# A change to a kernel

A Trainium2 kernel in raw Bass. Each change is traced through the code before it is run; then its result is given, and at the end why.

## The inputs

From the reference program:

~~~python
kernel_name = 'mk_conv_seq_d4_conv_nchw128_r2_a26876'
~~~

The reference program's inputs, by name, type and shape:

~~~text
x: float32 [4, 64, 32, 32]
L0_conv_w1: float32 [64, 64]
L0_conv_b1: float32 [64]
L0_conv_w2: float32 [64, 64]
L0_conv_b2: float32 [64]
L0_conv_w3: float32 [64, 64]
L0_conv_b3: float32 [64]
L0_conv_wd1: float32 [64, 64]
L0_conv_bd1: float32 [64]
L0_conv_wd2: float32 [64, 64]
L0_conv_bd2: float32 [64]
L0_conv_alpha: float32 []
L1_conv_w1: float32 [64, 64, 3, 3]
L1_conv_alpha1: float32 [1]
L1_conv_gamma1: float32 [64]
L1_conv_beta1: float32 [64]
L1_conv_w2: float32 [64, 64, 3, 3]
L1_conv_alpha2: float32 [1]
L1_conv_gamma2: float32 [64]
L1_conv_beta2: float32 [64]
L2_conv_w1: float32 [64, 64, 3, 3]
L2_conv_w2: float32 [64, 64, 3, 3]
L2_conv_gamma1: float32 [64]
L2_conv_beta1: float32 [64]
L2_conv_mean1: float32 [64]
L2_conv_var1: float32 [64]
L2_conv_gamma2: float32 [64]
L2_conv_beta2: float32 [64]
L2_conv_mean2: float32 [64]
L2_conv_var2: float32 [64]
L3_conv_w1: float32 [16, 64]
L3_conv_g1: float32 [16]
L3_conv_b1: float32 [16]
L3_conv_x_min: float32 [16, 4]
L3_conv_x_max: float32 [16, 4]
L3_conv_y_min: float32 [16, 4]
L3_conv_y_max: float32 [16, 4]
L3_conv_g2: float32 [64]
L3_conv_b2: float32 [64]
~~~

## The kernel

This version passes the check below. Parts that the changes do not touch are left out, as marked.

~~~python
from contextlib import ExitStack
import concourse.bass as bass
from concourse import mybir
F32 = mybir.dt.float32
BF16 = mybir.dt.bfloat16
ALU = mybir.AluOpType
ACT = mybir.ActivationFunctionType
AX = mybir.AxisListType
NB, C, H, W = 4, 64, 32, 32
S2 = W // 2
HW = H * W
HALF = H * S2
JT = HW // 128
RP = H + 2
PAD = RP * S2
OC, BOX = 16, 4
# ... lines 17 to 20 left out
LSQ_G = float((C * C * 9 * QP) ** -0.5)
MEAN_N = NB * HW
(P_B1, P_B2, P_B3, P_BD1, P_BD2, P_ALPHA, P_LA, P_L1G, P_L1B, P_L2G, P_L2B, P_L2M, P_L2V, P_G1, P_BT1,
 P_G2, P_BT2, P_XMAX, P_XMIN, P_YMAX, P_YMIN, P_W1) = (
    0, 1, 2, 3, 4, 5, 6, 8, 10, 12, 14, 16, 18, 20, 21, 22, 38, 54, 118, 182, 246, 310)
P_COLS = 326
K_ID, K_AVG2, K_AVG8, K_AVGQ, K_IR, K_IR1, K_JW, K_JW1, K_MASK = 0, 128, 256, 384, 512, 544, 576, 608, 640
K_COLS = 644
WA_COLS = 512
# ... lines 30 to 36 stand in the diff
        for t in range(JT):
# ... lines 38 to 51 stand in the diff
    with ExitStack() as ctx:
        def sb(name, shape, dt=F32):
            return ctx.enter_context(nc.sbuf_tensor(name, [128] + shape, dt))
        def sem(name):
            return ctx.enter_context(nc.semaphore(name))
        def sems(name, n):
            return [sem(f"{name}{i}") for i in range(n)]
        parm = sb("parm", [P_COLS])
# ... lines 60 to 65 left out
        box_t = sb("box_t", [3, C * H])
        rows_w = sb("rows_w", [OC, BOX * H])
        w1f = sb("w1f", [OC])
        w1p = sb("w1p", [3, OC], BF16)
        wp = sb("wp", [3, 2 * OC], BF16)
# ... lines 71 to 91 left out
        st2 = sb("st2", [OC, 6])
        f1 = [sb(f"f1_{i}", [OC]) for i in range(12)]
        f_avgs = sb("f_avgs", [OC, 6])
        f_vars = sb("f_vars", [OC, 2])
        f_dev = sb("f_dev", [OC, 2])
        f_sq = sb("f_sq", [OC, 2])
        f_a = sb("f_a", [OC])
        f_b = sb("f_b", [OC])
        att = ExitStack()
        def sa(name, shape, dt=F32):
            return att.enter_context(nc.sbuf_tensor(name, [128] + shape, dt))
# ... lines 103 to 110 stand in the diff
        rb = sa("rb", [HW])
        rc = sa("rc", [HW])
        b11 = sa("b11", [2, HW], BF16)
        b22 = sa("b22", [2, HW], BF16)
        b31 = sa("b31", [2, HW], BF16)
        c12 = sa("c12", [2, HW], BF16)
        c13 = sa("c13", [2, HW], BF16)
        d32 = sa("d32", [2, JT, C])
        dz = sa("dz", [4, C])
        probs = sa("probs", [3, HW])
        nmax = sa("nmax", [NB * JT])
        zsum = sa("zsum", [NB * JT])
        rz = sa("rz", [NB * JT])
# ... lines 124 to 130 stand in the diff
        b3b = wr[:, 0:128]
        brow = sa("brow", [C])
        att.close()
        cols_blk = sb("cols_blk", [C, NB, W])
        y2 = sb("y2", [NB, 2, PAD])
        y3 = sb("y3", [NB, 2, PAD])
# ... lines 137 to 141 left out
        hblk = sb("hblk", [OC, 128])
        edge_buf = [rows_w[:].rearrange("q o n -> q (o n)")] + [box_t[:, i, :] for i in range(3)]
        xf, fo, ts = (box_t[:, i, :].rearrange("q (o n) -> q o n", o=OC) for i in range(3))
        ps = ctx.enter_context(nc.psum_tensor("ps", [128, 8, 512], F32))
        def slot(u):
            n = slot_of[u]
            return ps[:, 2 * n:2 * n + 2, :].rearrange("q a n -> q (a n)")
        def blk(y, b, q0=0, q1=128):
            return y[q0:q1, b, 0, S2:S2 + HALF].rearrange("q (r s) -> q r s", s=S2)
        def shadow(y, b, half, skew):
            q0 = 64 * half
            first = 0 if (skew and half) else S2
            v = y[q0:q0 + 64, b, 1, first:first + HALF].rearrange("q (r s) -> q r s", s=S2)
            return (v[:, :, 1:S2], slice(0, S2 - 1)) if half else (v[:, :, 0:S2 - 1], slice(1, S2))
        x_in = sems("x_in", NB)
        x_cast, x_top, x_res, x_mid, x_parts = (sem(n) for n in ("x_cast", "x_top", "x_res", "x_mid", "x_parts"))
        b_hi, b_res, b_mid, b_lo, b_rep = (sem(n) for n in ("b_hi", "b_res", "b_mid", "b_lo", "b_rep"))
# ... lines 159 to 168 stand in the diff
        gen, p1_done, p2_done, p3_done, r_done = (sems(n, 3) for n in (
            "gen", "p1_done", "p2_done", "p3_done", "r_done"))
        conv_done = sems("conv_done", 4)
        wq_ready = sems("wq_ready", 4)
        wq_zero, y1_zero, y2_zero, y3_zero, hblk_zero = (sem(n) for n in (
            "wq_zero", "y1_zero", "y2_zero", "y3_zero", "hblk_zero"))
        tanh_done, wmax_part, wmax_done = sem("tanh_done"), sem("wmax_part"), sem("wmax_done")
        rows_ready, cols_ready, cols_placed = sem("rows_ready"), sem("cols_ready"), sem("cols_placed")
        wp_ready, id_ready = sem("wp_ready"), sem("id_ready")
        ev_var, ev_sqrt, ev_ready = sem("ev_var"), sem("ev_sqrt"), sem("ev_ready")
        bn_mv, bn_avg, bn_var, bn_sqrt, bn_ready = (sems(n, 2) for n in (
            "bn_mv", "bn_avg", "bn_var", "bn_sqrt", "bn_ready"))
        sum_ready = sem("sum_ready")
        q_relu, q_int, q_ready = sem("q_relu"), sem("q_int"), sem("q_ready")
        x15_ready, o_sum, o_clip, xi_ready = sem("x15_ready"), sem("o_sum"), sem("o_clip"), sem("xi_ready")
        h_raw, h_mv, h_avg, h_var, h_vavg, h_ve, h_sqrt, h_ab, h_ready = (sem(n) for n in (
            "h_raw", "h_mv", "h_avg", "h_var", "h_vavg", "h_ve", "h_sqrt", "h_ab", "h_ready"))
        tr_ready, hblk_act, hblk_dve = sem("tr_ready"), sem("hblk_act"), sem("hblk_dve")
        t_ready, ts_act, ts_dve, f_ready = sem("t_ready"), sem("ts_act"), sem("ts_dve"), sem("f_ready")
        xt_ready, xf_ready = sem("xt_ready"), sem("xf_ready")
        f_stat, f_avg, f_sqr, f_vavg, f_ve, f_sqrt, f_bias, f_xb, f_add, f_out = (sem(n) for n in (
            "f_stat", "f_avg", "f_sqr", "f_vavg", "f_ve", "f_sqrt", "f_bias", "f_xb", "f_add", "f_out"))
        chain = sem("dve_chain")
        pchain = sem("pool_chain")
        stored, f_out_dve = sem("stored"), sem("f_out_dve")
        warm = part[0][:, 0, 0, 0:512]
        block = ctx.enter_context(nc.Block())
        @block.sync
        def _(sp):
            sp.dma_start(xd[0:64, 0, :], x[:, 0:HW]).then_inc(x_in[0], 16)
            sp.dma_start(parm[:], par).then_inc(par_in, 16)
            sp.dma_start(consts[:], cst).then_inc(cst_in, 16)
            for b in range(1, NB):
                sp.dma_start(xd[0:64, b, :], x[:, b * HW:(b + 1) * HW]).then_inc(x_in[b], 16)
                sp.dma_start(xd[64:128, b, :], x[:, b * HW:(b + 1) * HW]).then_inc(x_in[b], 16)
# ... lines 204 to 211 left out
        def _(pe):
            mm = nc.tensor.matmul
            pe.wait_ge(warm_zero, 1)
            for _ in range(WARM):
                mm(ps[:, 6, :], warm[:, 0:128], warm, start=True, stop=True)
            def project_first(kind):
                o = slot((kind, 0))
                w0 = 0 if kind == "B" else 128
                for h in range(2):
                    cols = slice(512 * h, 512 * h + 512)
# ... lines 222 to 265 stand in the diff
                    for h in range(2):
                        last = mm(o[:, 512 * h:512 * h + 512], w[:, b % 2, j], m[:, b % 2, 512 * h:512 * h + 512],
                                  start=w is b11, stop=w is b31)
                last.then_inc(s_ready, 1)
            def values(g):
                b, t = divmod(g, JT)
                y = ps[:, 6 + b % 2, :]
# ... lines 273 to 282 stand in the diff
                              start=False, stop=t == JT - 1)
                last.then_inc(pv_done, 1)
# ... lines 285 to 294 stand in the diff
                if kind == "S":
                    scores(n, i)
                    if i >= LAG:
                        values(i - LAG)
                else:
                    project(n, kind, i)
            for g in range(NB * JT - LAG, NB * JT):
                values(g)
            def convolve(k, b):
                bank = ps[:, 4 * (k % 2) + b, :]
# ... lines 305 to 311 left out
                for i in range(nparts):
                    if k < 3:
                        pe.wait_ge((p1_done, p2_done, p3_done)[i][k], b + 1)
                    for j, off in enumerate(offs):
                        last = mm(bank, wq[:, k, j, :], part[i][:, b, int(j >= 3), off:off + HALF],
                                  start=i == 0 and j == 0, stop=i == nparts - 1 and j == len(offs) - 1)
                last.then_inc(conv_done[k], 1)
# ... lines 319 to 329 left out
            pe.wait_ge(wp_ready, 1)
            pe.wait_ge(id_ready, 1)
            def residual(b, s):
                col = xi[:, b, :].rearrange("q (r s) -> q r s", s=S2)[:, :, s]
                pick = ident_bf[:].rearrange("q (p o x) -> q p o x", p=2, x=BOX)
                for x_ in range(BOX):
                    last = mm(ps[32 * x_:32 * x_ + 32, 4 + b, 32 * s:32 * s + 32], col, pick[:, :, :, x_],
                              start=True, stop=True)
                return last
            for b in range(NB):
                pe.wait_ge(xi_ready, b + 1)
                for i in range(3):
                    last = mm(ps[32 * b:32 * b + 32, 0, :], wp[:, i, :], xi[:, b, :], start=i == 0, stop=i == 2)
                if b == NB - 1:
                    last.then_inc(h_raw, 1)
                for s in range(S2):
                    last = residual(b, s)
                last.then_inc(xt_ready, 1)
            pe.wait_ge(h_mv, 1)
            mm(ps[:, 2, 0:2], consts[:, K_AVG8:K_AVG8 + 128], hmv[:], start=True, stop=True).then_inc(h_avg, 1)
            pe.wait_ge(h_var, 1)
            mm(ps[:, 2, 2:3], consts[:, K_AVG8:K_AVG8 + 128], h1[1][:], start=True, stop=True).then_inc(h_vavg, 1)
            pe.wait_ge(h_ready, 1)
            for sq in range(4):
                last = mm(ps[:, 1, 128 * sq:128 * sq + 128], hs[:, 128 * sq:128 * sq + 128], consts[:, K_ID:K_ID + 128], start=True, stop=True)
            last.then_inc(tr_ready, 1)
# ... lines 356 to 360 left out
            def box_rows(g):
                for o in range(4 * g, 4 * g + 4):
                    last = mm(ps[:, 4 + g, 128 * (o % 4):128 * (o % 4) + 128], hblk[:, o, :], rows_w[:, o, :],
                              start=True, stop=True)
                last.then_inc(t_ready, 1)
            def box_columns(g):
                pe.wait_ge(ts_act, g + 1)
                for o in range(4 * g, 4 * g + 4):
                    for x_ in range(BOX):
                        last = mm(ps[32 * x_:32 * x_ + 32, g, 128 * (o % 4):128 * (o % 4) + 128],
                                  ts[:, o, 32 * x_:32 * x_ + 32],
                                  cols_blk[:, BOX * o + x_].rearrange("q b j -> q (b j)"), start=True, stop=True)
                last.then_inc(f_ready, 1)
# ... lines 374 to 380 left out
            box_columns(3)
            pe.wait_ge(f_stat, 1)
            mm(ps[:, 4, 0:96], consts[:, K_AVGQ:K_AVGQ + 128], st2[:].rearrange("q o n -> q (o n)"),
               start=True, stop=True).then_inc(f_avg, 1)
            pe.wait_ge(f_sqr, 1)
            mm(ps[:, 4, 96:128], consts[:, K_AVGQ:K_AVGQ + 128], f_sq[:].rearrange("q o n -> q (o n)"),
# ... lines 387 to 400 stand in the diff
                o = slot((kind, 0))[:, cols]
                if kind == "C":
                    act.wait_ge(biases, 2)
# ... lines 404 to 413 stand in the diff
                run(b11[:, b % 2, :], b32[:], ACT.Copy).then_inc(b_hi, 1)
# ... lines 415 to 420 stand in the diff
                act.wait_ge(act_step, act_after[("C", b)])
                run(c12[0:64, b % 2, :], c32[0:64, :], ACT.Copy).then_inc(c_top, 1)
            def exponentials(g):
                act.wait_ge(max_ready, g + 1)
                if g >= 3:
                    act.wait_ge(pv_done, g - 2)
                run(probs[:, g % 3, :], slot(("S", g)), ACT.Exp, bias=nmax[:, g:g + 1], scale=-1.0,
                    accum_out=zsum[:, g:g + 1]).then_inc(act_step, 1)
            def copies(k, b, y, src, zeroed, skew, func, **kw):
                act.wait_ge(zeroed, 1)
                v = src.rearrange("q (r s) -> q r s", s=S2)
                run(blk(y, b), v, func, **{n: a[:] if hasattr(a, "dtype") else a for n, a in kw.items()})\
                    .then_inc(gen[k], 1)
                for half in range(2):
                    q = slice(64 * half, 64 * half + 64)
                    o, cols = shadow(y, b, half, skew)
                    run(o, v[q, :, cols], func, **{n: a[q] if hasattr(a, "dtype") else a for n, a in kw.items()})\
                        .then_inc(gen[k], 1)
            def first_part(k, b, y):
                act.wait_ge(gen[k], 3 * (b + 1))
                run(part[0][:, b].rearrange("q a n -> q (a n)"), y[:, b].rearrange("q a n -> q (a n)"), ACT.Copy)\
                    .then_inc(p1_done[k], 1)
# ... lines 443 to 472 stand in the diff
                if t == 5 and b >= 1:
                    first_part(0, b - 1, y1)
                if i == NB * JT - 3:
                    act.wait_ge(wconv_in, 16)
                    run(wraw[:, 2:4, 0:512], wraw[:, 2:4, 0:512], ACT.Tanh).then_inc(tanh_done, 1)
            block0_out(NB - 1)
            first_part(0, NB - 1, y1)
            act.wait_ge(ev_var, 1)
            run(ev[1][:], ev[0][:], ACT.Sqrt).then_inc(ev_sqrt, 1)
            act.wait_ge(bn_var[0], 1)
            run(bn[4][:, 0:1], bn[3][:, 0:1], ACT.Sqrt).then_inc(bn_sqrt[0], 1)
            act.wait_ge(bn_ready[0], 1)
            for b in range(NB):
                copies(1, b, y2, ps[:, b, :], y2_zero, False, ACT.Relu, bias=bn_b[:, 0:1], scale=bn_a[:, 0:1])
                first_part(1, b, y2)
            act.wait_ge(cols_ready, 1)
            for b in range(NB):
                run(cols_blk[:, :, b, :], box_t[:, 2, :].rearrange("q (k j) -> q k j", j=W), ACT.Copy,
                    scale=consts[:, K_MASK + b:K_MASK + b + 1]).then_inc(cols_placed, 1)
            act.wait_ge(bn_var[1], 1)
            run(bn[4][:, 1:2], bn[3][:, 1:2], ACT.Sqrt).then_inc(bn_sqrt[1], 1)
# ... lines 494 to 511 left out
            for b in range(NB):
# ... lines 513 to 515 left out
                if b == 2:
                    act.wait_ge(h_ve, 1)
                    run(h1[3][:], h1[2][:], ACT.Sqrt).then_inc(h_sqrt, 1)
# ... lines 519 to 523 left out
            for q in range(2):
                rows = slice(32 * q, 32 * q + 32)
                run(hblk[rows, :, rows], ps[rows, 1, :].rearrange("q (m o) -> q o m", o=OC), ACT.Copy)\
                    .then_inc(hblk_act, 1)
            for g in range(4):
                act.wait_ge(t_ready, g + 1)
                run(ts[:, 4 * g:4 * g + 4, :].rearrange("q o n -> q (o n)"), ps[:, 4 + g, :], ACT.Copy)\
                    .then_inc(ts_act, 1)
            act.wait_ge(f_ve, 1)
            run(f1[4][:], f1[3][:], ACT.Sqrt).then_inc(f_sqrt, 1)
            act.wait_ge(f_bias, 1)
            for o in range(OC):
                if o % 4 < RELU_ACT:
                    act.wait_ge(f_add, o + 1)
                    run(fo[:, o, :], fo[:, o, :], ACT.Relu, bias=f_b[:, o:o + 1]).then_inc(f_out, 1)
        @block.vector
        def _(dve):
            V = nc.vector
            links = [0]
            def link(ins):
                links[0] += 1
                ins.then_inc(chain, 1)
                dve.wait_ge(chain, links[0])
            def rstd(ve, s, work, scale_by, o):
                r, t, u = work
                link(V.reciprocal(r, s))
                link(V.tensor_tensor(t, ve, r, ALU.mult))
                link(V.tensor_tensor(t, t, s, ALU.add))
# ... lines 552 to 575 stand in the diff
                V.tensor_copy(w22[:], wr[:]).then_inc(w_parts, 1)
# ... lines 577 to 605 stand in the diff
                if b >= 2:
                    dve.wait_ge(dz_ready, JT * (b - 1))
                V.tensor_tensor(d32[:, b % 2], slot(("D", b))[:, 0:512].rearrange("q (t c) -> q t c", c=C),
                                brow[:].unsqueeze(1).to_broadcast([128, JT, C]), ALU.add).then_inc(d_done, 1)
            def normalise(g):
                b, t = divmod(g, JT)
                dve.wait_ge(act_step, act_after[("S", g)])
                V.reciprocal(rz[:, g:g + 1], zsum[:, g:g + 1]).then_inc(rz_ready, 1)
# ... lines 614 to 618 left out
                V.tensor_scalar(dz[:, g % 4, :], d32[:, b % 2, t, :], rz[:, g:g + 1], None, ALU.mult)\
                    .then_inc(dz_ready, 1)
            def split_residual(k, b, y):
# ... lines 622 to 624 left out
                V.tensor_tensor(res[:, b % 2, :], y[:, b].rearrange("q a n -> q (a n)"),
                                part[0][:, b].rearrange("q a n -> q (a n)"), ALU.subtract).then_inc(r_done[k], 1)
# ... lines 627 to 629 left out
            def place_b(k, src, nbw):
                for half in range(2):
                    q = slice(64 * half, 64 * half + 64)
# ... lines 633 to 642 left out
            def lsq_weights(k):
# ... lines 644 to 648 left out
                V.tensor_scalar(wq[:, k, 0:3, :], w[:, 0:NA].rearrange("q (a n) -> q a n", n=128), MAGIC, None,
                                ALU.subtract).then_inc(wq_ready[k], 3)
                for o, i in place_b(k, w, 3):
                    V.tensor_scalar(o, i, MAGIC, None, ALU.subtract).then_inc(wq_ready[k], 1)
# ... lines 653 to 656 left out
            def tanh_weights():
                dve.wait_ge(wmax_done, 1)
                link(V.tensor_scalar(wden[:], wmax_all[:], 2.0, None, ALU.mult))
                link(V.reciprocal(wden[:], wden[:]))
                for k in range(2, 4):
# ... lines 662 to 664 left out
                    link(V.tensor_scalar(w, wraw[:, k, 0:n], wden[:, k - 2:k - 1], 0.5, ALU.mult, ALU.add))
                    link(V.tensor_scalar(w, w, LEVELS, MAGIC, ALU.mult, ALU.add))
                    V.tensor_scalar(wq[:, k, 0:3, :], w[:, 0:NA].rearrange("q (a n) -> q a n", n=128), MAGIC,
                                    LEVELS / 2, ALU.subtract, ALU.subtract).then_inc(wq_ready[k], 3)
                    for o, i in place_b(k, w, 2):
                        V.tensor_scalar(o, i, MAGIC, LEVELS / 2, ALU.subtract, ALU.subtract).then_inc(wq_ready[k], 1)
# ... lines 671 to 673 left out
            def clip_edges(i):
                v = edge_buf[i]
                dve.wait_ge(edge_sum, i + 1)
                V.tensor_scalar(v, v, 0.0, 1.0, ALU.max, ALU.min).then_inc(edge_clip, 1)
            def zero_borders(y, skew, zeroed):
                steps = [y[:, :, :, 0:S2], y[:, :, :, PAD - S2:PAD]]
                v = y[:, :, 1, :].rearrange("q b (r s) -> q b r s", s=S2)
                steps += [v[0:64, :, :, S2 - 1], v[64:128, :, :, 0]]
                if skew:
                    steps.append(v[64:128, :, RP - 2, :])
                for v in steps[:-1]:
# ... lines 685 to 698 stand in the diff
                if kind != "S":
                    continue
                b, t = divmod(i, JT)
                dve.wait_ge(s_ready, i + 1)
# ... lines 703 to 721 stand in the diff
                        split_residual(0, b - 1, y1)
                    elif t == 7:
                        split_second(0, b - 1)
                if i == JT:
                    lsq_scales()
                if i == 2 * JT:
                    lsq_weights(0)
                if i == NB * JT - 5:
                    clip_edges(0)
                if i == NB * JT - 4:
                    clip_edges(1)
            normalise(NB * JT - 1)
# ... lines 734 to 740 left out
            dve.wait_ge(pv_done, NB * JT)
            zero_borders(y2, False, y2_zero)
            eg, eb, em, evv = (parm[:, p:p + 2] for p in (P_L2G, P_L2B, P_L2M, P_L2V))
            V.tensor_scalar(ev[0][:], evv, EPS, None, ALU.add).then_inc(ev_var, 1)
            dve.wait_ge(ev_sqrt, 1)
            rstd(ev[0][:], ev[1][:], (ev[2][:], ev[3][:], ev[4][:]), eg, ev[5][:])
            link(V.tensor_tensor(ev[6][:], em, ev[5][:], ALU.mult))
# ... lines 748 to 750 left out
            V.tensor_scalar(ev_scale[:, 1:2], ev[5][:, 1:2], 2.0 / LEVELS, None, ALU.mult).then_inc(ev_ready, 1)
# ... lines 752 to 755 left out
            def normalisation(k):
# ... lines 757 to 763 left out
                V.tensor_scalar(bn[3][:, c], bn[6][:, c], bn[0][:, c], EPS, ALU.mult, ALU.add).then_inc(bn_var[k], 1)
# ... lines 765 to 767 left out
                V.scalar_tensor_tensor(bn_b[:, c], bn[5][:, c], bn_a[:, c], parm[:, P_L1B + k:P_L1B + k + 1],
                                       ALU.mult, ALU.add).then_inc(bn_ready[k], 1)
# ... lines 770 to 785 left out
            def add_residual(b):
                if b >= 2:
                    dve.wait_ge(gen[2], 3 * (b - 1))
                V.scalar_tensor_tensor(tmp[:, b % 2, :].rearrange("q (r s) -> q r s", s=S2),
                                       ps[:, 4 + b, :].rearrange("q (r s) -> q r s", s=S2), bn_a[:, 1:2],
                                       blk(y1, b), ALU.mult, ALU.add).then_inc(sum_ready, 1)
            def round_inner(b):
                v = tmp[:, b % 2, :]
                dve.wait_ge(q_relu, b + 1)
                V.tensor_scalar(v, v, LEVELS, MAGIC, ALU.min, ALU.add).then_inc(q_int, 1)
                dve.wait_ge(q_int, b + 1)
                v = v.rearrange("q (r s) -> q r s", s=S2)
                V.tensor_scalar(blk(part[0], b), v, MAGIC, None, ALU.subtract).then_inc(q_ready, 1)
                for half in range(2):
                    q = slice(64 * half, 64 * half + 64)
                    o, cols = shadow(part[0], b, half, True)
                    V.tensor_scalar(o, v[q, :, cols], MAGIC, None, ALU.subtract).then_inc(q_ready, 1)
            def outer(b):
# ... lines 804 to 808 left out
                V.tensor_scalar(xi[:, b, :], v, MAGIC, MAGIC, ALU.add, ALU.subtract).then_inc(xi_ready, 1)
# ... lines 810 to 836 left out
            V.scalar_tensor_tensor(h1[1][:], h1[0][:], h1[0][:], hmv[:, 1:2], ALU.mult, ALU.add).then_inc(h_var, 1)
            dve.wait_ge(h_vavg, 1)
            V.tensor_scalar(h1[2][:], ps[:, 2, 2:3], LEVELS ** -2, EPS, ALU.mult, ALU.add).then_inc(h_ve, 1)
# ... lines 840 to 849 left out
            for o in range(OC):
                if o % 4 == 0:
                    dve.wait_ge(f_ready, o // 4 + 1)
                last = V.bn_stats(st2[:, o, :], ps[:, o // 4, 128 * (o % 4):128 * (o % 4) + 128])
            last.then_inc(f_stat, 1)
# ... lines 855 to 862 left out
            V.tensor_tensor(f_sq[:], f_dev[:], f_dev[:], ALU.mult).then_inc(f_sqr, 1)
# ... lines 864 to 866 left out
            link(V.scalar_tensor_tensor(f1[5][:], f1[1][:], 1.0 / 64, f1[2][:], ALU.mult, ALU.add))
            V.tensor_scalar(f1[3][:], f1[5][:], EPS, None, ALU.add).then_inc(f_ve, 1)
            dve.wait_ge(f_sqrt, 1)
            rstd(f1[3][:], f1[4][:], (f1[6][:], f1[7][:], f1[8][:]), parm[:, P_G2:P_G2 + OC], f_a[:])
            link(V.tensor_tensor(f1[9][:], mean[:], f_a[:], ALU.mult))
            V.tensor_tensor(f_b[:], parm[:, P_BT2:P_BT2 + OC], f1[9][:], ALU.subtract).then_inc(f_bias, 1)
            dve.wait_ge(f_bias, 1)
            for o in range(OC):
                V.scalar_tensor_tensor(fo[:, o, :], ps[:, o // 4, 128 * (o % 4):128 * (o % 4) + 128], f_a[:, o:o + 1],
                                       xf[:, o, :], ALU.mult, ALU.add).then_inc(f_add, 1)
                if o % 4 >= RELU_ACT:
                    dve.wait_ge(f_add, o + 1)
                    V.tensor_scalar(fo[:, o, :], fo[:, o, :], f_b[:, o:o + 1], 0.0, ALU.add, ALU.max)\
                        .then_inc(f_out_dve, 1)
        @block.gpsimd
        def _(pool):
            G = nc.gpsimd
            links = [0]
            def link(ins):
                links[0] += 1
                ins.then_inc(pchain, 1)
                pool.wait_ge(pchain, links[0])
            G.memset(wq[:], 0.0).then_inc(wq_zero, 1)
            pool.wait_ge(wq_zero, 1)
            G.memset(y1[:], 0.0).then_inc(y1_zero, 1)
            pool.wait_ge(y1_zero, 1)
# ... lines 893 to 939 stand in the diff
                                part[1][:, b].rearrange("q a n -> q (a n)"), ALU.subtract)\
                    .then_inc(p3_done[k], 1)
                pool.wait_ge(p3_done[k], b + 1)
            def edge(i, offset, table):
                G.tensor_tensor(edge_buf[i].rearrange("q (k j) -> q k j", j=W),
                                parm[:, offset:offset + C].unsqueeze(2).to_broadcast([128, C, W]),
# ... lines 946 to 967 stand in the diff
            edge(3, P_YMIN, K_JW)
            third_part(0, 2)
            third_part(0, 3)
            pool.wait_ge(wmax_part, 1)
            G.partition_all_reduce(wmax_all[:], wmax[:], 128, bass.bass_isa.ReduceOp.max).then_inc(wmax_done, 1)
            pool.wait_ge(wmax_done, 1)
            pool.wait_ge(edge_clip, 2)
            G.tensor_tensor(edge_buf[0], edge_buf[0], edge_buf[1], ALU.subtract).then_inc(rows_ready, 1)
            pool.wait_ge(rows_ready, 1)
            pool.wait_ge(edge_clip, 4)
            G.tensor_tensor(edge_buf[3], edge_buf[2], edge_buf[3], ALU.subtract).then_inc(cols_ready, 1)
            pool.wait_ge(cols_ready, 1)
            pool.wait_ge(y2_zero, 1)
            G.memset(hblk[:], 0.0).then_inc(hblk_zero, 1)
            pool.wait_ge(hblk_zero, 1)
            for k in (1, 2):
                for b in range(NB):
                    third_part(k, b)
# ... lines 986 to 1002 left out
def kernel(**inputs):
# ... lines 1004 to 1011 left out
    wa = np.concatenate([twice(twice(l0["w1"].T), 1), twice(twice(l0["w2"].T), 1), twice(twice(l0["w3"]), 1),
# ... lines 1013 to 1026 left out
    cols = [column(a["L0_conv_" + n], 2) for n in ("b1", "b2", "b3", "bd1", "bd2")]
# ... lines 1028 to 1039 left out
    args = [nc.dram_tensor(n, v.shape, mybir.dt.from_np(v.dtype), kind="ExternalInput").ap() for n, v in sent.items()]
    args.append(nc.dram_tensor("out", (128, OC * 128), F32, kind="ExternalOutput").ap())
# ... lines 1042 to 1045 left out
~~~

## The check

Each version is built for the chip and then run in the instruction-level simulator with its race detector on. The run must end, and the outputs must be finite and agree with the reference within bounds. A version can fail by a data race, a semaphore race, a deadlock, NaN or inf, wrong values, a read of memory that it has not written, or a refusal by the build. The simulator fills memory that was never written with NaN and refuses most reads of bytes that still belong to an earlier tile.

## Change 1, to the kernel above

~~~diff
--- before.py
+++ after.py
@@ -30,7 +30,11 @@
 NA, NBW = 384, 192
 WARM = 6
 RELU_ACT = 3
+DIRECT = 4
+B_AFTER, D_AFTER = 1, 5
 LAG = 2
+def c_after(b):
+    return DIRECT - 1 if b == 0 else 2
 def attention_uses():
     uses = [("C", 0), ("B", 0)]
     for b in range(NB):
@@ -38,14 +42,14 @@
             uses.append(("S", b * JT + t))
             if b == 0 and t == 0:
                 uses.append(("D", 0))
-            if b + 1 < NB and t in (1, 2, 4):
-                uses.append(({1: "B", 2: "C", 4: "D"}[t], b + 1))
+            if b + 1 < NB and t in (B_AFTER, c_after(b), D_AFTER):
+                uses.append(({B_AFTER: "B", c_after(b): "C", D_AFTER: "D"}[t], b + 1))
     return uses
 def build(nc, x, wa, wconv, par, cst, out):
     uses = attention_uses()
     by_act, by_dve = [], []
-    for kind, _ in uses:
-        by_act.append((by_act[-1] if by_act else 0) + (kind != "D"))
+    for n, (kind, _) in enumerate(uses):
+        by_act.append((by_act[-1] if by_act else 0) + (kind != "D" and n >= 2))
         by_dve.append((by_dve[-1] if by_dve else 0) + (kind == "D"))
     act_after = {u: by_act[n] for n, u in enumerate(uses)}
     slot_of = {u: n % 3 for n, u in enumerate(uses)}
@@ -103,8 +107,9 @@
         wraw = sa("wraw", [4, NA + NBW])
         wtmp = sa("wtmp", [2, NA + NBW])
         xd = sa("xd", [NB, HW])
-        x12 = sa("x12", [NB, HW], BF16)
-        x13 = sa("x13", [NB, HW], BF16)
+        x12 = sa("x12", [NB - 1, HW], BF16)
+        x13 = sa("x13", [NB - 1, HW], BF16)
+        bhalf = sa("bhalf", [128 * DIRECT])
         rx = sa("rx", [HW])
         b32 = sa("b32", [HW])
         c32 = sa("c32", [HW])
@@ -124,7 +129,7 @@
         wsrc = sa("wsrc", [WA_COLS - 256])
         wsp = sa("wsp", [384])
         wr = sa("wr", [384])
-        whalf = sa("whalf", [256])
+        whalf = sa("whalf", [384])
         w11 = sa("w11", [384], BF16)
         w22 = sa("w22", [384], BF16)
         w31 = sa("w31", [384], BF16)
@@ -159,10 +164,9 @@
         c_hi, c_top, c_res, c_mid, c_lo = (sem(n) for n in ("c_hi", "c_top", "c_res", "c_mid", "c_lo"))
         par_in, wa_in, cst_in, wconv_in = (sem(n) for n in ("par_in", "wa_in", "cst_in", "wconv_in"))
         w_sum, w_fold, w_parts, biases = (sem(n) for n in ("w_sum", "w_fold", "w_parts", "biases"))
-        warm_zero, w_half, first_ready, first_act, b_half = (sem(n) for n in (
-            "warm_zero", "w_half", "first_ready", "first_act", "b_half"))
-        c_half, edge_sum, edge_clip = sem("c_half"), sem("edge_sum"), sem("edge_clip")
-        first_act2 = sem("first_act2")
+        warm_zero, w_half, first_ready, first_act, bhalf_ready = (sem(n) for n in (
+            "warm_zero", "w_half", "first_ready", "first_act", "bhalf_ready"))
+        wsrc_in, edge_sum, edge_clip = sem("wsrc_in"), sem("edge_sum"), sem("edge_clip")
         act_step, d_done = sem("act_step"), sem("d_done")
         bc_ready, d_ready, s_ready = sem("bc_ready"), sem("d_ready"), sem("s_ready")
         max_ready, rz_ready, dz_ready, pv_done = sem("max_ready"), sem("rz_ready"), sem("dz_ready"), sem("pv_done")
@@ -222,44 +226,56 @@
                     mm(o[:, cols], whalf[:, w0:w0 + 128], xd[:, 0, cols], start=True, stop=True).then_inc(first_ready, 1)
             def wait_slot(n):
                 if n >= 3:
-                    if uses[n - 3][0] == "D":
+                    if n < 5:
+                        pe.wait_ge(first_act, 2 * (n - 2))
+                    elif uses[n - 3][0] == "D":
                         pe.wait_ge(d_done, by_dve[n - 3])
                     else:
                         pe.wait_ge(act_step, by_act[n - 3])
             def project(n, kind, b):
-                if kind == "B" or b == 0:
-                    pe.wait_ge(x_top, b + 1)
-                    pe.wait_ge(x_parts, b + 1)
+                if kind == "B":
+                    pe.wait_ge(x_top, b)
+                    pe.wait_ge(x_parts, b)
                     pe.wait_ge(w_parts, 4)
                 wait_slot(n)
                 o = slot((kind, b))
                 if kind == "D":
+                    if b == 0:
+                        pe.wait_ge(w_half, 3)
                     for t in range(JT):
                         cols = slice(128 * t, 128 * t + 128)
-                        mm(o[:, 64 * t:64 * t + 64], x12[:, b, cols], w11[:, 320:384], start=True, stop=False)
-                        mm(o[:, 64 * t:64 * t + 64], x12[:, b, cols], w22[:, 320:384], start=False, stop=False)
-                        last = mm(o[:, 64 * t:64 * t + 64], x13[:, b, cols], w31[:, 320:384], start=False, stop=True)
+                        v = o[:, 64 * t:64 * t + 64]
+                        if b == 0:
+                            last = mm(v, xd[:, 0, cols], whalf[:, 320:384], start=True, stop=True)
+                            continue
+                        mm(v, x12[:, b - 1, cols], w11[:, 320:384], start=True, stop=False)
+                        mm(v, x12[:, b - 1, cols], w22[:, 320:384], start=False, stop=False)
+                        last = mm(v, x13[:, b - 1, cols], w31[:, 320:384], start=False, stop=True)
                     last.then_inc(d_ready, 1)
                     return
                 w0 = 0 if kind == "B" else 128
                 for h in range(2):
                     cols = slice(512 * h, 512 * h + 512)
-                    mm(o[:, cols], w11[:, w0:w0 + 128], x12[:, b, cols], start=True, stop=False)
-                    mm(o[:, cols], w22[:, w0:w0 + 128], x12[:, b, cols], start=False, stop=False)
-                    last = mm(o[:, cols], w31[:, w0:w0 + 128], x13[:, b, cols], start=False, stop=True)
+                    mm(o[:, cols], w11[:, w0:w0 + 128], x12[:, b - 1, cols], start=True, stop=False)
+                    mm(o[:, cols], w22[:, w0:w0 + 128], x12[:, b - 1, cols], start=False, stop=False)
+                    last = mm(o[:, cols], w31[:, w0:w0 + 128], x13[:, b - 1, cols], start=False, stop=True)
                 last.then_inc(bc_ready, 1)
             def scores(n, g):
                 b, t = divmod(g, JT)
                 if g == 0:
-                    pe.wait_ge(act_step, 2)
-                    pe.wait_ge(c_half, 2)
-                    pe.wait_ge(b_half, 1)
-                elif g == JT // 2:
-                    pe.wait_ge(b_half, 2)
-                elif t == 0:
-                    for s in (b_hi, b_mid, b_lo, b_rep, c_top, c_mid, c_lo):
-                        pe.wait_ge(s, b)
+                    pe.wait_ge(first_act, 2)
+                    pe.wait_ge(bhalf_ready, 1)
+                elif g == DIRECT or t == 0:
+                    for s in (b_hi, b_mid, b_lo, b_rep, c_top, c_hi, c_mid, c_lo):
+                        pe.wait_ge(s, b + 1)
                 wait_slot(n)
+                if g < DIRECT:
+                    for h in range(2):
+                        cols = slice(512 * h, 512 * h + 512)
+                        last = mm(slot(("S", g))[:, cols], bhalf[:, 128 * g:128 * g + 128], c32[:, cols],
+                                  start=True, stop=True)
+                    last.then_inc(s_ready, 1)
+                    return
                 o = slot(("S", g))
                 j = slice(128 * t, 128 * t + 128)
                 for w, m in ((b11, c12), (b22, c12), (b31, c13)):
@@ -273,10 +289,12 @@
                 if t == 0:
                     if b >= 2:
                         pe.wait_ge(gen[0], 3 * (b - 1))
-                    for w, m in ((w11, x12), (w22, x12), (w31, x13)):
+                    terms = [(w, m[:, b - 1, :]) for w, m in ((w11, x12), (w22, x12), (w31, x13))] if b else \
+                        [(whalf, xd[:, 0, :])]
+                    for n, (w, m) in enumerate(terms):
                         for p in range(2):
-                            mm(y[64 * p:64 * p + 64, :], w[:, 256:320], m[:, b, 512 * p:512 * p + 512],
-                               start=w is w11, stop=False)
+                            mm(y[64 * p:64 * p + 64, :], w[:, 256:320], m[:, 512 * p:512 * p + 512],
+                               start=n == 0, stop=False)
                 pe.wait_ge(dz_ready, g + 1)
                 for p in range(2):
                     last = mm(y[64 * p:64 * p + 64, :], dz[:, g % 4, :], probs[:, g % 3, 512 * p:512 * p + 512],
@@ -285,10 +303,10 @@
             pe.wait_ge(x_in[0], 32)
             pe.wait_ge(w_half, 1)
             project_first("C")
+            project_first("B")
             pe.wait_ge(w_sum, 2)
             mm(ps[:, 7, 0:64], wsrc[0:64, 0:128], wsp[0:64, 256:320], start=True, stop=True)
-            mm(ps[:, 7, 64:128], b3b[0:64], wsp[0:64, 256:320], start=True, stop=True).then_inc(w_fold, 1)
-            project_first("B")
+            mm(ps[:, 7, 64:128], b3b[0:64, :], wsp[0:64, 256:320], start=True, stop=True).then_inc(w_fold, 1)
             for n, (kind, i) in enumerate(uses):
                 if n < 2:
                     continue
@@ -387,14 +405,14 @@
                start=True, stop=True).then_inc(f_vavg, 1)
         @block.scalar
         def _(act):
+            act.dma_start(wsp[:, 0:256], wa[:, 0:256]).then_inc(wa_in, 16)
             act.dma_start(xd[64:128, 0, :], x[:, 0:HW]).then_inc(x_in[0], 16)
-            act.dma_start(wsp[:, 0:256], wa[:, 0:256]).then_inc(wa_in, 16)
-            act.dma_start(wsrc[:], wa[:, 256:512]).then_inc(wa_in, 16)
+            act.dma_start(wsrc[:], wa[:, 256:512]).then_inc(wsrc_in, 16)
             def run(o, i, f, **kw):
                 return nc.scalar.activation(o, i, f, **kw)
             def x_first(b):
                 act.wait_ge(x_in[b], 32)
-                run(x13[:, b, :], xd[:, b, :], ACT.Copy).then_inc(x_cast, 1)
+                run(x13[:, b - 1, :], xd[:, b, :], ACT.Copy).then_inc(x_cast, 1)
             def first_out(kind, h):
                 cols = slice(512 * h, 512 * h + 512)
                 act.wait_ge(first_ready, 1 + h + 2 * (kind == "B"))
@@ -404,10 +422,8 @@
                     run(c32[:, cols], o, ACT.Identity, bias=nb2[:], scale=-1.0).then_inc(first_act, 1)
                 else:
                     run(b32[:, cols], o, ACT.Identity, bias=parm[:, P_B1:P_B1 + 1]).then_inc(first_act, 1)
-                    act.wait_ge(first_act, 3 + h)
-                    run(b11[:, 0, cols], b32[:, cols], ACT.Copy).then_inc(first_act2, 1)
             def b_out(b):
-                act.wait_ge(par_in, 16)
+                act.wait_ge(b_res, b)
                 act.wait_ge(bc_ready, 2 * b - 1)
                 run(b32[:], slot(("B", b)), ACT.Identity, bias=parm[:, P_B1:P_B1 + 1]).then_inc(act_step, 1)
                 act.wait_ge(act_step, act_after[("B", b)])
@@ -415,6 +431,7 @@
             def b_repeat(b):
                 run(b31[64:128, b % 2, :], b32[64:128, :], ACT.Copy).then_inc(b_rep, 1)
             def c_out(b):
+                act.wait_ge(c_res, b)
                 act.wait_ge(bc_ready, 2 * b)
                 run(c32[:], slot(("C", b)), ACT.Identity, bias=nb2[:], scale=-1.0).then_inc(act_step, 1)
             def c_repeat(b):
@@ -443,30 +460,32 @@
             def block0_out(b):
                 act.wait_ge(pv_done, JT * (b + 1))
                 copies(0, b, y1, ps[:, 6 + b % 2, :], y1_zero, False, ACT.Identity, bias=bd[:, 0:1])
+            act.wait_ge(warm_zero, 1)
+            run(zsum[:, 0:1], warm[:, 0:1], ACT.Exp)
             act.wait_ge(par_in, 16)
             first_out("C", 0)
             first_out("C", 1)
-            act.wait_ge(first_act, 2)
-            run(c12[0:64, 0, :], c32[0:64, :], ACT.Copy).then_inc(act_step, 1)
             first_out("B", 0)
             first_out("B", 1)
-            run(b31[64:128, 0, :], b32[64:128, :], ACT.Copy).then_inc(act_step, 1)
-            x_first(0)
+            act.wait_ge(first_act, 4)
+            run(c12[0:64, 0, :], c32[0:64, :], ACT.Copy).then_inc(c_top, 1)
+            run(b11[:, 0, :], b32[:], ACT.Copy).then_inc(b_hi, 1)
             x_first(1)
+            run(b31[64:128, 0, :], b32[64:128, :], ACT.Copy).then_inc(b_rep, 1)
             for kind, i in uses:
                 if kind != "S":
                     continue
                 b, t = divmod(i, JT)
-                if t == 0 and b + 2 < NB:
+                if t == (3 if b == 0 else 0) and b + 2 < NB:
                     x_first(b + 2)
                 exponentials(i)
                 if b + 1 < NB:
-                    if t == 1:
+                    if t == B_AFTER:
                         b_out(b + 1)
-                    elif t == 2:
+                    if t == c_after(b):
                         c_out(b + 1)
                         b_repeat(b + 1)
-                    elif t == 3:
+                    if t == c_after(b) + 1:
                         c_repeat(b + 1)
                 if t == 4 and b >= 1:
                     block0_out(b - 1)
@@ -552,24 +571,28 @@
                 link(V.reciprocal(u, t))
                 link(V.scalar_tensor_tensor(o, u, 2.0, scale_by, ALU.mult, ALU.mult))
             V.memset(warm, 0.0).then_inc(warm_zero, 1)
-            dve.wait_ge(wa_in, 32)
-            V.tensor_scalar(whalf[:], wsp[:, 0:256], 0.5, None, ALU.mult).then_inc(w_half, 1)
-            V.tensor_tensor(wsp[:, 256:320], wsrc[:, 128:192], wsrc[:, 192:256], ALU.add).then_inc(w_sum, 1)
+            dve.wait_ge(wa_in, 16)
+            V.tensor_scalar(whalf[:, 0:256], wsp[:, 0:256], 0.5, None, ALU.mult).then_inc(w_half, 1)
             dve.wait_ge(par_in, 16)
             V.tensor_scalar(nb2[:], parm[:, P_B2:P_B2 + 1], -1.0, None, ALU.mult).then_inc(biases, 1)
             V.tensor_tensor(bd[:], parm[:, P_BD1:P_BD1 + 1], parm[:, P_BD2:P_BD2 + 1], ALU.add).then_inc(biases, 1)
             V.tensor_copy(b3b, parm[:, P_B3:P_B3 + 1].to_broadcast([128, 128])).then_inc(w_sum, 1)
+            dve.wait_ge(wsrc_in, 16)
+            V.tensor_tensor(wsp[:, 256:320], wsrc[:, 128:192], wsrc[:, 192:256], ALU.add).then_inc(w_sum, 1)
+            dve.wait_ge(w_sum, 2)
+            V.tensor_scalar(whalf[:, 256:320], wsp[:, 256:320], 0.5, None, ALU.mult).then_inc(w_half, 1)
             def x_top_copy(b):
                 dve.wait_ge(x_in[b], 32)
-                V.tensor_copy(x12[0:64, b, :], xd[0:64, b, :]).then_inc(x_top, 1)
+                V.tensor_copy(x12[0:64, b - 1, :], xd[0:64, b, :]).then_inc(x_top, 1)
             def x_middle(b):
-                dve.wait_ge(x_res, b + 1)
-                V.tensor_copy(x12[64:128, b, :], rx[64:128, :]).then_inc(x_mid, 1)
+                dve.wait_ge(x_res, b)
+                V.tensor_copy(x12[64:128, b - 1, :], rx[64:128, :]).then_inc(x_mid, 1)
             def weight_parts():
                 dve.wait_ge(w_fold, 1)
                 alpha = parm[:, P_ALPHA:P_ALPHA + 1]
                 link(V.tensor_scalar(wsp[:, 320:384], ps[:, 7, 0:64], alpha, None, ALU.mult))
                 link(V.tensor_scalar(brow[:], ps[:, 7, 64:128], alpha, None, ALU.mult))
+                V.tensor_scalar(whalf[:, 320:384], wsp[:, 320:384], 0.5, None, ALU.mult).then_inc(w_half, 1)
                 V.tensor_copy(w11[:], wsp[:]).then_inc(w_parts, 1)
                 dve.wait_ge(w_parts, 1)
                 link(V.tensor_tensor(wr[:], wsp[:], w11[:], ALU.subtract))
@@ -577,29 +600,17 @@
                 dve.wait_ge(w_parts, 2)
                 V.tensor_tensor(w31[0:64, :], wr[0:64, :], w22[0:64, :], ALU.subtract).then_inc(w_parts, 1)
                 V.tensor_copy(w31[64:128, :], wsp[64:128, :]).then_inc(w_parts, 1)
-            def c_split_first(h):
-                cols = slice(512 * h, 512 * h + 512)
-                low = slice(64, 128)
-                dve.wait_ge(first_act, 1 + h)
-                link(V.tensor_copy(c13[:, 0, cols], c32[:, cols]))
-                link(V.tensor_tensor(rc[low, cols], c32[low, cols], c13[low, 0, cols], ALU.subtract))
-                link(V.tensor_copy(c12[low, 0, cols], rc[low, cols]))
-                V.tensor_tensor(c13[low, 0, cols], rc[low, cols], c12[low, 0, cols], ALU.subtract).then_inc(c_half, 1)
-            def b_split_first(h):
-                cols = slice(512 * h, 512 * h + 512)
-                dve.wait_ge(first_act2, 1 + h)
-                link(V.tensor_tensor(rb[:, cols], b32[:, cols], b11[:, 0, cols], ALU.subtract))
-                link(V.tensor_copy(b22[:, 0, cols], rb[:, cols]))
-                V.tensor_tensor(b31[0:64, 0, cols], rb[0:64, cols], b22[0:64, 0, cols], ALU.subtract)\
-                    .then_inc(b_half, 1)
             def b_middle(b):
-                dve.wait_ge(b_res, b)
+                dve.wait_ge(b_res, b + 1)
                 V.tensor_copy(b22[:, b % 2, :], rb[:]).then_inc(b_mid, 1)
             def c_first(b):
-                dve.wait_ge(act_step, act_after[("C", b)])
+                if b:
+                    dve.wait_ge(act_step, act_after[("C", b)])
+                else:
+                    dve.wait_ge(first_act, 2)
                 V.tensor_copy(c13[:, b % 2, :], c32[:]).then_inc(c_hi, 1)
             def c_middle(b):
-                dve.wait_ge(c_res, b)
+                dve.wait_ge(c_res, b + 1)
                 V.tensor_copy(c12[64:128, b % 2, :], rc[64:128, :]).then_inc(c_mid, 1)
             def d_out(b):
                 dve.wait_ge(d_ready, b + 1)
@@ -685,14 +696,14 @@
                     link(V.memset(v, 0.0))
                 V.memset(steps[-1], 0.0).then_inc(zeroed, 1)
                 dve.wait_ge(zeroed, 1)
-            x_top_copy(0)
-            c_split_first(0)
-            c_split_first(1)
-            b_split_first(0)
-            b_split_first(1)
+            def half_of_b():
+                dve.wait_ge(first_act, 3)
+                V.tensor_scalar(bhalf[:], b32[:, 0:128 * DIRECT], 0.5, None, ALU.mult).then_inc(bhalf_ready, 1)
+            x_top_copy(1)
+            half_of_b()
+            c_first(0)
             weight_parts()
-            x_middle(0)
-            x_top_copy(1)
+            x_middle(1)
             for kind, i in uses:
                 if kind == "D":
                     d_out(i)
@@ -703,19 +714,21 @@
                 V.tensor_reduce(nmax[:, i:i + 1], slot(("S", i)), AX.X, ALU.min).then_inc(max_ready, 1)
                 if i >= 1:
                     normalise(i - 1)
-                if i == 0:
-                    x_middle(1)
+                if i == 1:
+                    b_middle(0)
+                if i == 3:
+                    c_middle(0)
                 if b + 1 < NB:
-                    if t == 3:
+                    if t == c_after(b) + 1:
                         c_first(b + 1)
-                    elif t == 4:
+                    if t == (3 if b == 0 else 4):
                         b_middle(b + 1)
-                    elif t == 5:
+                    if t == c_after(b) + 3:
                         c_middle(b + 1)
                 if b + 2 < NB:
                     if t == 1:
                         x_top_copy(b + 2)
-                    elif t == 2:
+                    elif t == (6 if b == 0 else 3):
                         x_middle(b + 2)
                 if b >= 1:
                     if t == 6:
@@ -893,47 +906,35 @@
             pool.wait_ge(cst_in, 16)
             G.tensor_copy(ident_bf[:], consts[:, K_ID:K_ID + 128]).then_inc(id_ready, 1)
             pool.wait_ge(id_ready, 1)
-            pool.wait_ge(par_in, 16)
-            w1 = parm[:, P_W1:P_W1 + OC]
-            link(G.memset(wp[:], 0.0))
-            link(G.tensor_copy(w1p[:, 0, :], w1))
-            link(G.tensor_tensor(w1f[:], w1, w1p[:, 0, :], ALU.subtract))
-            link(G.tensor_copy(w1p[:, 1, :], w1f[:]))
-            link(G.tensor_tensor(w1p[:, 2, :], w1f[:], w1p[:, 1, :], ALU.subtract))
-            link(G.tensor_copy(wp[0:64, :, 0:OC], w1p[0:64]))
-            G.tensor_copy(wp[64:128, :, OC:2 * OC], w1p[64:128]).then_inc(wp_ready, 1)
-            pool.wait_ge(wp_ready, 1)
             def x_residual(b):
-                if b:
-                    pool.wait_ge(x_parts, b)
-                pool.wait_ge(x_cast, b + 1)
-                G.tensor_tensor(rx[64:128, :], xd[64:128, b, :], x13[64:128, b, :], ALU.subtract)\
+                pool.wait_ge(x_cast, b)
+                G.tensor_tensor(rx[64:128, :], xd[64:128, b, :], x13[64:128, b - 1, :], ALU.subtract)\
                     .then_inc(x_res, 1)
-                pool.wait_ge(x_res, b + 1)
+                pool.wait_ge(x_res, b)
             def x_third(b):
-                pool.wait_ge(x_mid, b + 1)
-                G.tensor_tensor(x13[64:128, b, :], rx[64:128, :], x12[64:128, b, :], ALU.subtract)\
+                pool.wait_ge(x_mid, b)
+                G.tensor_tensor(x13[64:128, b - 1, :], rx[64:128, :], x12[64:128, b - 1, :], ALU.subtract)\
                     .then_inc(x_parts, 1)
-                pool.wait_ge(x_parts, b + 1)
+                pool.wait_ge(x_parts, b)
             def b_residual(b):
-                pool.wait_ge(b_hi, b)
+                pool.wait_ge(b_hi, b + 1)
                 G.tensor_tensor(rb[:], b32[:], b11[:, b % 2, :], ALU.subtract).then_inc(b_res, 1)
-                pool.wait_ge(b_res, b)
+                pool.wait_ge(b_res, b + 1)
             def b_third(b):
-                pool.wait_ge(b_mid, b)
+                pool.wait_ge(b_mid, b + 1)
                 G.tensor_tensor(b31[0:64, b % 2, :], rb[0:64, :], b22[0:64, b % 2, :], ALU.subtract)\
                     .then_inc(b_lo, 1)
-                pool.wait_ge(b_lo, b)
+                pool.wait_ge(b_lo, b + 1)
             def c_residual(b):
-                pool.wait_ge(c_hi, b)
+                pool.wait_ge(c_hi, b + 1)
                 G.tensor_tensor(rc[64:128, :], c32[64:128, :], c13[64:128, b % 2, :], ALU.subtract)\
                     .then_inc(c_res, 1)
-                pool.wait_ge(c_res, b)
+                pool.wait_ge(c_res, b + 1)
             def c_third(b):
-                pool.wait_ge(c_mid, b)
+                pool.wait_ge(c_mid, b + 1)
                 G.tensor_tensor(c13[64:128, b % 2, :], rc[64:128, :], c12[64:128, b % 2, :], ALU.subtract)\
                     .then_inc(c_lo, 1)
-                pool.wait_ge(c_lo, b)
+                pool.wait_ge(c_lo, b + 1)
             def third_part(k, b):
                 pool.wait_ge(p2_done[k], b + 1)
                 G.tensor_tensor(part[2][:, b].rearrange("q a n -> q (a n)"), res[:, b % 2, :],
@@ -946,22 +947,40 @@
                                 consts[:, table:table + W].unsqueeze(1).to_broadcast([128, C, W]), ALU.add)\
                     .then_inc(edge_sum, 1)
                 pool.wait_ge(edge_sum, i + 1)
-            x_residual(0)
-            x_third(0)
             x_residual(1)
+            b_residual(0)
             x_third(1)
-            for b in range(NB - 1):
-                if b + 2 < NB:
-                    x_residual(b + 2)
-                    b_residual(b + 1)
-                    x_third(b + 2)
-                else:
-                    b_residual(b + 1)
-                b_third(b + 1)
-                c_residual(b + 1)
-                c_third(b + 1)
-                if b >= 1:
-                    third_part(0, b - 1)
+            b_third(0)
+            c_residual(0)
+            c_third(0)
+            pool.wait_ge(par_in, 16)
+            w1 = parm[:, P_W1:P_W1 + OC]
+            link(G.memset(wp[:], 0.0))
+            link(G.tensor_copy(w1p[:, 0, :], w1))
+            link(G.tensor_tensor(w1f[:], w1, w1p[:, 0, :], ALU.subtract))
+            link(G.tensor_copy(w1p[:, 1, :], w1f[:]))
+            link(G.tensor_tensor(w1p[:, 2, :], w1f[:], w1p[:, 1, :], ALU.subtract))
+            link(G.tensor_copy(wp[0:64, :, 0:OC], w1p[0:64]))
+            G.tensor_copy(wp[64:128, :, OC:2 * OC], w1p[64:128]).then_inc(wp_ready, 1)
+            pool.wait_ge(wp_ready, 1)
+            b_residual(1)
+            b_third(1)
+            x_residual(2)
+            c_residual(1)
+            c_third(1)
+            x_third(2)
+            x_residual(3)
+            b_residual(2)
+            x_third(3)
+            b_third(2)
+            c_residual(2)
+            c_third(2)
+            third_part(0, 0)
+            b_residual(3)
+            b_third(3)
+            c_residual(3)
+            c_third(3)
+            third_part(0, 1)
             edge(0, P_XMAX, K_IR1)
             edge(1, P_XMIN, K_IR)
             edge(2, P_YMAX, K_JW1)
~~~

### Trace

1. Hunks in order.
- Constants `DIRECT`, `B_AFTER`, `D_AFTER` and `c_after` are added, and the order of `uses` moves. `by_act` now skips C0 and B0.
- `x12` and `x13` lose one image, `bhalf` is added, and `whalf` grows to 384 columns.
- Semaphores `b_half`, `c_half` and `first_act2` go. `bhalf_ready` and `wsrc_in` come.
- PE: D0, S0 to S3 and the first product of `values(0)` run in fp32 from `whalf`, `xd`, `bhalf` and `c32`. `wait_slot` gets a case for n < 5, and B's first projection moves before the fold.
- ACT: the weight DMA goes first, with a dummy Exp into `zsum[:, 0:1]`. Image 0's splits signal `c_top`, `b_hi` and `b_rep`, and new `b_res` and `c_res` waits appear.
- DVE: weight halves are split, and image 0's middle parts go to i = 1 and i = 3.
- Pool: indices shift, image 0's residuals are added, the `wp` work moves later, and the loop is unrolled.

2. The order of `uses`. Running it gives 0 C0, 1 B0, 2 S0, 3 D0, 4 S1, 5 B1, 6 S2, 7 S3, 8 C1, 9 S4, 10 S5, 11 D1, 12 S6, 13 S7, 14 S8, 15 S9, 16 B2, 17 S10, 18 C2. `by_act` is 0, 0, 1, 1, 2, 3, 4, 5, 6, 7. ACT issues exp0, exp1, `b_out(1)`, exp2, exp3, `c_out(1)`, exp4, so `act_step` reads 1 to 7 in the same order. For b = 1 it is exp8, exp9, B2, exp10, C2, which matches. The old increments for image 0 moved to other semaphores, so the count has no offset.

3. Slot reuse. n = 3 is D0 in slot 0, over C0: `pe.wait_ge(first_act, 2 * (n - 2))` is 2, both halves of C read. n = 4 is S1 in slot 1, over B0: value 4. n = 5 is B1 over S0: `act_step` 1. n = 6 is S2 over D0: `d_done` 1. n = 8 is C1 over B1: `act_step` 3. n = 11 is D1 over C1: 6. The fold uses bank 7, and `weight_parts` reads it before `w_parts` 4, which PE awaits at B1, long before `values(8)` writes bank 7. No bank is shared unordered.

4. Direct scores. `bhalf` reads `b32[:, 0:512]` after `first_act` 3, and those are exactly the columns of B's half 0. 128·4 = 512 covers g = 0 to 3. PE waits `first_act` 2 for `c32` and `bhalf_ready` 1. Rows are held twice, so half of B summed over 128 rows gives the sum over 64. Both operands are fp32 and each output is 512 columns, one bank. Correct values.

5. Can `c_out(1)` overwrite `c32` while S3 reads it? ACT issues it after exp3, which needs `max_ready` 4, hence `s_ready` 4. DVE's `c_first(0)` and Pool's `c_residual(0)` also read it: `act.wait_ge(c_res, b)` with b = 1 covers both through `c_hi`. For `b32`, `b_res` 1 covers Pool, and `half_of_b` is covered through S0 and exp0.

6. `whalf` parts. `w_half` goes 1 (columns 0:256), 2 (256:320, after `w_sum` 2), 3 (320:384, after a `link` on `wsp`). `project_first` needs 1. D0 waits 3, and `values(0)` comes later on PE at S2, so its read of 256:320 is covered as well. `values(0)` starts with `start=n == 0` for each 64-partition half in separate quadrants, then accumulates. `wsp[:, 320:384]` has both row halves, since the stationary `wsrc[0:64, 0:128]` has 128 columns. `b3b` lives in `wr`, which is rewritten only after `w_fold`.

7. DMA counts. `wa_in` now gets one DMA and is awaited at 16. `wsrc` has its own semaphore, awaited before the sum. `x_in[0]` still gets 32 from two DMAs and is awaited at the full count. The Trainium skill's DMA page says only the full count shows landing, and each wait here is for a full count.

8. Image 0's bf16 parts. S4 waits `b_hi, b_mid, b_lo, b_rep, c_top, c_hi, c_mid, c_lo` at 1. Pool runs `x_residual(1)`, `b_residual(0)`, `x_third(1)`, `b_third(0)`, `c_residual(0)`, `c_third(0)`. `b_mid` 1 comes at DVE i = 1 and `c_mid` 1 at i = 3. Of PE's work, DVE i = 3 needs nothing past S3, issued before S4. `b_middle(1)`, also at i = 3, comes after `c_middle(0)` and needs `b_res` 2. Pool reaches that after `c_third(0)` and the `wp` block, with `b_hi` 2 from `b_out(1)`. No cycle.

9. Could B1 stall? It needs `x_parts` 1: `x_first(1)` on ACT, `x_residual(1)`, `x_middle(1)` before the DVE loop, `x_third(1)`. Pool's `b_residual(0)` needs `b_hi` 1, which ACT issues before `x_first(1)`. `weight_parts` needs `w_fold`, which PE reaches without DVE loop work. It proceeds.

10. Middle trips. Pool: `b_residual(1)`, `b_third(1)` (i = 3), `x_residual(2)` (`x_first(2)` before exp3), `c_residual(1)` (`c_first(1)` at i = 4, after `act_step` 6), `c_third(1)` (i = 6), `x_third(2)` (i = 6, after `c_middle(1)`). S8 needs all at 2, and B2 needs `x_parts` 2: both met. Then `x_residual(3)` (before exp8), `b_residual(2)` (ACT, i = 9), `x_third(3)` (i = 11), `b_third(2)` (12), `c_third(2)` (13), `third_part(0, 0)` (i = 15).

11. Last trips. `b_residual(3)` follows exp17, `b_third(3)` i = 20, `c_third(3)` i = 21, `third_part(0, 1)` i = 23. Edges 0 and 1 precede the clips at i = 27 and 28, and `third_part(0, 2)` stands after all four edges. D2 follows S13 with `dz_ready` 8 already met.

12. Buffer reuse. `rx`, `rb` and `rc` are rewritten by Pool only after the matching `_third`, which waited for the DVE reader. `b11[:, 0]` is rewritten in `b_out(2)` after exp9, so S4 to S7 have read it, and `b_res` 2 covers Pool. `c13[:, 0]` is rewritten at i = 11, also after its readers. `x12` and `x13` are indexed b − 1, 0 to 2, never reused.

13. Dummy Exp. It reads `warm` after `warm_zero`. `zsum[:, 0:1]` is written again by exp0 on the same ACT queue, a strict FIFO by the Trainium skill's page on TensorE queues. FIFO order alone would not prove completion, but exp0 also lies behind semaphores raised by later ACT work (`first_act` 4). DVE reads only after `act_step` 1.

14. Space and overlay. −4096 + 2048 + 512 bytes is smaller than before. `cols_blk` stays over `wraw`, `wtmp`, `xd` and the start of `x12`. `y2` now covers the rest of `x12`, `x13`, `bhalf`, `rx` and part of `b32`. DVE zeroes its borders after `pv_done` 32, when all these have been read. `y3` and later tenants have their writers partly left out; the shifted tenants under them are dead by `pv_done` 32 too.

15. Moved `wp` block: it waits `par_in` itself, and PE reads `wp` after `wp_ready`. The removed semaphores have no printed use left.

16. Weighing. No fault was found. The riskiest new access is PE's read of `c32` in S3 against `c_out(1)`, closed by `act.wait_ge(max_ready, g + 1)` in exp3. The longest wait chain, at S4 and i = 3, resolves. The residual risk lies in left-out lines. The forecast is that the check will be passed.

Verdict before the run: it passes the check (chance of passing: 88 in 100).

### Result

The version passed the check.

## Why change 1 passed

A near version failed with a data race:

~~~text
RaceCondition: Single-core race (core 0)
WRITE(b32) without proper synchronization with prior op READ(b32) which is Pool instruction #13, but this WRITE is only synchronized with Pool instructions through #11.
Prior Instruction I-2265 :  PL TensorTensor wait:S[b_hi]>=1 out=[dt.float32@rb_set:[[1024, 128], [1, 1024]]] in=[dt.float32@b32_set:[[1024, 128], [1, 1024]], dt.bfloat16@b11_set:[[2048, 128], [1, 1024]]] op=AluOpType.subtract  update:S[b_res]++1
[cut]
~~~

From that version to this one (the hunks that bear on the fault; 4 others are left out):

~~~diff
--- before.py
+++ after.py
@@ -424,4 +424,5 @@
                     run(b32[:, cols], o, ACT.Identity, bias=parm[:, P_B1:P_B1 + 1]).then_inc(first_act, 1)
             def b_out(b):
+                act.wait_ge(b_res, b)
                 act.wait_ge(bc_ready, 2 * b - 1)
                 run(b32[:], slot(("B", b)), ACT.Identity, bias=parm[:, P_B1:P_B1 + 1]).then_inc(act_step, 1)
@@ -431,4 +432,5 @@
                 run(b31[64:128, b % 2, :], b32[64:128, :], ACT.Copy).then_inc(b_rep, 1)
             def c_out(b):
+                act.wait_ge(c_res, b)
                 act.wait_ge(bc_ready, 2 * b)
                 run(c32[:], slot(("C", b)), ACT.Identity, bias=nb2[:], scale=-1.0).then_inc(act_step, 1)
@@ -947,9 +949,9 @@
                 pool.wait_ge(edge_sum, i + 1)
             x_residual(1)
+            b_residual(0)
+            x_third(1)
+            b_third(0)
             c_residual(0)
-            x_third(1)
             c_third(0)
-            b_residual(0)
-            b_third(0)
             pool.wait_ge(par_in, 16)
             w1 = parm[:, P_W1:P_W1 + OC]
~~~

The weak place is `b_out(1)`, which rewrites `b32` right after exp1, three score steps before S4 makes PE wait for image 0's bf16 parts. Pool now reads `b32` in `b_residual(0)`. Before the change, `b_split_first` did that on DVE ahead of the first `max_ready`, so the wait in `exponentials` protected it.

Here `act.wait_ge(b_res, b)` with b = 1 holds the write until that read has completed. Pool's order is a second guard: `b_residual(0)` and its own wait on `b_res` stand before `x_third(1)`, and B1 waits for `x_parts` 1.

The near version had neither guard. Its Pool order was `x_third(1)`, `c_third(0)`, `b_residual(0)`. The message names the `b32` read with `b_hi>=1` as Pool #13 and the write as ordered only through #11. Number 11 is likely `x_third(1)`, reached through `x_parts`, B1 and `bc_ready`.

`c32` has the same shape: `c_residual(0)` follows `x_third(1)`, so `act.wait_ge(c_res, b)` carries that case. No printed run removes this wait alone (not run).

The deciding rule, from the message and code: a write must be ordered after every earlier read on another engine.

On a chip. No chip run of this version is shown, and a pass in the simulator leaves that open.

The trace in hindsight. Step 5 decided it: starting from PE's read of `c32`, it also named Pool's reads of `b32` and `c32` when `b_out(1)` and `c_out(1)` overwrite them, and closed both with `b_res` 1 and `c_res` 1. The near version raced on the `b32` pair. Step 16 ranked PE's read of `c32` in S3 as riskiest; the near run showed the Pool read of `b32` to be the exposed one.

The recount agrees for the `uses` order, `act_step` 1 to 7, the slot waits, DVE trips 3, 6, 11, 12, 13, 15, 20, 21 and 23, and the byte change of −4096 + 2048 + 512.

Step 14 rests partly on left-out lines for `y3` and later tenants. The pass settles that doubt for the simulator.

To carry over. When a split of a single-buffered source moves to another engine, check that the next write of that source waits for that engine's read. An indirect chain counts only if the read stands before the link that the chain signals.
